# A change to a kernel

A Trainium2 kernel in Tile for eight cores. Each change is traced through the code before it is run; then its result is given, and at the end why.

## The reference

~~~python
import numpy as np
import jax
import jax.numpy as jnp
def _softmax(x, axis=-1):
    return jax.nn.softmax(x, axis=axis)
def _gelu(x):
    return jax.nn.gelu(x, approximate=True)
def _silu(x):
    return jax.nn.silu(x)
def _sigmoid(x):
    return jax.nn.sigmoid(x)
def _layernorm(x, axis=-1, eps=1e-5):
    m = jnp.mean(x, axis=axis, keepdims=True)
    v = jnp.var(x, axis=axis, keepdims=True)
    return (x - m) / jnp.sqrt(v + eps)
def _scatter_add(tgt, idx, src, axis=0):
    return tgt.at[idx].add(src)
def _segment_sum(src, seg, n):
    return jax.ops.segment_sum(src, seg, n)
kernel_name = 'mk_adj_preln_d2_adj_64_eb52b3'
def setup_float32(seed: int = 0):
    np.random.seed(seed)
    _w = jnp.asarray
    def _rec_inputs():
        import jax
        import jax.numpy as jnp
        _gk = jax.random.key(0)
        x = -0.006082 + 1.001 * jax.random.normal(jax.random.fold_in(_gk, 1), (128, 128, 64), jnp.float32)
        _a = jax.random.bernoulli(jax.random.fold_in(_gk, 2), 0.0625, (128, 128, 128))
        _a = jnp.logical_or(_a, jnp.swapaxes(_a, -1, -2))
        _a = jnp.logical_or(_a, jnp.eye(128, dtype=bool))
        _af = _a.astype(jnp.float32)
        _af = _af * jax.random.uniform(jax.random.fold_in(_gk, 3), (128, 128, 128), jnp.float32, 0.05, 4.42607)
        adj = _af
        return x, adj
    x, adj = _rec_inputs()
    def _L0_gnn_setup():
        import jax, jax.numpy as jnp
        import numpy as np
        key = jax.random.key(0)
        ks = jax.random.split(key, 6)
        B, N, F, H, O = (2, 512, 64, 192, 64)
        x = jax.random.normal(ks[0], (B, N, F), dtype=jnp.float32)
        adj = jax.random.normal(ks[1], (B, N, N), dtype=jnp.float32)
        W1 = jax.random.normal(ks[2], (2 * F, H), dtype=jnp.float32) * (1.0 / np.sqrt(2 * F))
        b1 = jax.random.normal(ks[3], (H,), dtype=jnp.float32) * 0.02
        W2 = jax.random.normal(ks[4], (H, O), dtype=jnp.float32) * (1.0 / np.sqrt(H))
        b2 = jax.random.normal(ks[5], (O,), dtype=jnp.float32) * 0.02
        return {'x': x, 'adj': adj, 'W1': W1, 'b1': b1, 'W2': W2, 'b2': b2}
    _L0_gnn_all = _L0_gnn_setup()
    _L0_gnn_in = {k: v for k, v in _L0_gnn_all.items() if k in ('W1', 'b1', 'W2', 'b2', )}
    del _L0_gnn_all
    def _L1_gnn_setup():
        import jax, jax.numpy as jnp
        import numpy as np
        B, N, F_IN, F_OUT = (32, 2048, 64, 64)
        key = jax.random.key(0)
        k1, k2, k3 = jax.random.split(key, 3)
        vertices = jax.random.normal(k1, (B, N, F_IN), dtype=jnp.float32)
        g_mat = jax.random.uniform(k2, (B, N, N), dtype=jnp.float32)
        W = jax.random.normal(k3, (F_OUT, F_IN), dtype=jnp.float32) * (1.0 / np.sqrt(F_IN))
        return {'vertices': vertices, 'g_mat': g_mat, 'W': W}
    _L1_gnn_all = _L1_gnn_setup()
    _L1_gnn_in = {k: v for k, v in _L1_gnn_all.items() if k in ('W', )}
    del _L1_gnn_all
    return {
        "x": x,
        "adj": adj,
        "L0_gnn_W1": _L0_gnn_in["W1"],
        "L0_gnn_b1": _L0_gnn_in["b1"],
        "L0_gnn_W2": _L0_gnn_in["W2"],
        "L0_gnn_b2": _L0_gnn_in["b2"],
        "L1_gnn_W": _L1_gnn_in["W"],
    }
def reference_float32(x, adj, L0_gnn_W1, L0_gnn_b1, L0_gnn_W2, L0_gnn_b2, L1_gnn_W):
    import jax
    import jax.numpy as jnp
    def _L0_gnn_ref(x, adj, W1, b1, W2, b2):
        import jax, jax.numpy as jnp
        import numpy as np
        F = x.shape[-1]
        mask = (adj > 0.0).astype(x.dtype)
        W1a, W1b = (W1[:F], W1[F:])
        xj_proj = x @ W1a
        diff = x[:, :, None, :] - x[:, None, :, :]
        h = jax.nn.relu(xj_proj[:, :, None, :] + diff @ W1b + b1)
        hm = jnp.einsum('bjkh,bjk->bjh', h, mask)
        deg = jnp.sum(mask, axis=-1)
        return hm @ W2 + deg[..., None] * b2
    def _L1_gnn_ref(vertices, g_mat, W):
        import jax, jax.numpy as jnp
        import numpy as np
        B, N, F_IN, F_OUT = (32, 2048, 64, 64)
        agg = jnp.einsum('bnm,bmf->bnf', g_mat, vertices)
        out = jnp.einsum('bnf,of->bno', agg, W)
        return out
    h = jnp.maximum(_layernorm(x, axis=-1), 0.0)
    x = x + _L0_gnn_ref(h, adj, L0_gnn_W1, L0_gnn_b1, L0_gnn_W2, L0_gnn_b2)
    h = jnp.maximum(_layernorm(x, axis=-1), 0.0)
    x = x + _L1_gnn_ref(h, adj, L1_gnn_W)
    return x
_drawn_inputs = setup_float32
def setup_float32(seed=0):
    import zlib
    import numpy as np
    out = dict(_drawn_inputs(seed))
    spreads = {}
    factors = {}
    for name, (base, spread) in spreads.items():
        noise = np.random.default_rng([zlib.crc32(name.encode()), seed]).standard_normal(out[name].shape)
        drawn = base * np.exp(spread * noise) if base else spread * noise
        out[name] = jnp.asarray(drawn.astype(out[name].dtype))
    for name, factor in factors.items():
        out[name] = (out[name] * factor).astype(out[name].dtype)
    return out
def setup_inputs():
    return {k: jnp.asarray(v).astype(jnp.bfloat16) for k, v in setup_float32(0).items()}
def reference(**inputs):
    out = reference_float32(**{k: v.astype(jnp.float32) for k, v in inputs.items()})
    return jax.tree.map(lambda v: v.astype(jnp.bfloat16), out)
~~~

## The kernel

This version passes the check below.

~~~python
from contextlib import ExitStack
import concourse.bass as bass
from concourse import mybir
from concourse.masks import make_identity, make_upper_triangular
BF = mybir.dt.bfloat16
F32 = mybir.dt.float32
ALU = mybir.AluOpType
ACTF = mybir.ActivationFunctionType
ENG = mybir.EngineType
NG = 16
NP = 8
F = 64
H = 192
T0 = 19
EB = 128
NON = 512.0
GROUPS = [[0], [1, 2], [3, 4], [5, 6], [7]]
SLOTG = [[0], [1, 2], [3, 4], [5, 6, 7]]
POOLT = ()
STEP = 1600.0
LAG = 3
FBP = 5
XH = T0 // 2
CHUNKS = ["A0", "B0", "A1", "B1", "XA", "XB", "L"]
LAST = ["A0", "A1", "XA", "L", "B0", "B1", "XB"]
def input_shard_spec():
    s = ("core_a", "core_b", "hbm")
    return {"x": (s, None, None), "adj": (s, None, None)}
def kernel(tc, ins, outs):
    nc = tc.nc
    x, adj, out = ins["x"], ins["adj"], outs[0]
    w1, b1, w2, b2, wl1 = (ins[k] for k in ("L0_gnn_W1", "L0_gnn_b1", "L0_gnn_W2", "L0_gnn_b2", "L1_gnn_W"))
    mm = nc.tensor.matmul
    kw = dict(skip_group_check=True)
    act = nc.scalar.activation
    dve, pool = nc.vector, nc.gpsimd
    with ExitStack() as es:
        cst = es.enter_context(tc.sbuf_pool(name="cst", bufs=1))
        wk = es.enter_context(tc.sbuf_pool(name="wk", bufs=2))
        wk3 = es.enter_context(tc.sbuf_pool(name="wk3", bufs=3))
        ev = es.enter_context(tc.sbuf_pool(name="ev", bufs=4))
        pg = es.enter_context(tc.psum_pool(name="pg", bufs=2))
        pa = es.enter_context(tc.psum_pool(name="pa", bufs=1))
        pm = es.enter_context(tc.psum_pool(name="pm", bufs=3))
        A = cst.tile([128, NG, 128], BF, name="A")
        X = cst.tile([128, NG, F], BF, name="X")
        W1 = cst.tile([128, 2, H], BF, name="W1")
        W2t = cst.tile([128, F], BF, name="W2t")
        W2bd = cst.tile([128, 128], BF, name="W2bd")
        Wn = cst.tile([128, 128], BF, name="Wn")
        b22 = cst.tile([128, 256], BF, name="b22")
        b1b = cst.tile([128, 448], BF, name="b1b")
        h2s = [cst.tile([128, 192], BF, name=f"h2_{k}") for k in range(3)]
        b1T = cst.tile([128, 256], BF, name="b1T")
        W2x = cst.tile([128, F], BF, name="W2x")
        RC = cst.tile([128, 448], BF, name="RC")
        RN = cst.tile([128, 448], BF, name="RN")
        LP = cst.tile([128, 512], BF, name="LP")
        b1r = cst.tile([128, H], BF, name="b1r")
        VC = cst.tile([128, 128], BF, name="VC")
        ident = cst.tile([128, 128], BF, name="ident")
        tri = cst.tile([128, 128], BF, name="tri")
        stri = cst.tile([128, 128], BF, name="stri")
        trb = cst.tile([128, 128], BF, name="trb")
        iot = cst.tile([128, EB], F32, name="iot")
        iob = cst.tile([128, EB], F32, name="iob")
        o128 = cst.tile([128, 128], BF, name="o128")
        epsc = cst.tile([128, 1], F32, name="epsc")
        zero = cst.tile([128, 1], F32, name="zero")
        wz = cst.tile([128, 128], BF, name="wz")
        warm = cst.tile([128, 1], F32, name="warm")
        mhalf = cst.tile([128, NG], F32, name="mhalf")
        m128 = cst.tile([128, 128], BF, name="m128")
        one = cst.tile([128, 1], BF, name="one")
        S1 = cst.tile([128, H], BF, name="S1")
        W1bT = cst.tile([128, 256], BF, name="W1bT")
        WTbd = cst.tile([128, 128], BF, name="WTbd")
        XR = cst.tile([128, NG, F], F32, name="XR")
        adjT = cst.tile([128, NG * 128], BF, name="adjT")
        RK = cst.tile([128, NG * 128], BF, name="RK")
        mk = cst.tile([128, NG * 128], BF, name="mk")
        mvx = cst.tile([128, NG, 2], F32, name="mvx")
        rsx = cst.tile([128, NG], F32, name="rsx")
        mks = cst.tile([128, NG * 128], BF, name="mks")
        nem = cst.tile([128, NG * 128], BF, name="nem")
        ones = cst.tile([128, 128], BF, name="ones")
        t0c = cst.tile([128, 1], F32, name="t0c")
        offs = cst.tile([128, 2, NG], F32, name="offs")
        offb = cst.tile([128, NG], BF, name="offb")
        E8 = [cst.tile([128, 8, 2, F], BF, name=f"E8_{p}") for p in range(NP - 1)]
        E8 += [cst.tile([128, 8, F], BF, name=f"E8_{NP - 1}{g}") for g in range(2)]
        def adj_load(eng, a, b):
            eng.dma_start(out=A[:, a:b, :], in_=adj[a:b].rearrange("g j k -> j g k"))
        def x_load(eng, a, b):
            eng.dma_start(out=X[:, a:b, :], in_=x[a:b].rearrange("g j f -> j g f"))
        def gcols(g, n=1):
            return slice(g * 128, (g + n) * 128)
        clock = {"now": 0.0, "pool": 4000.0}
        def on_pool(ns):
            clock["pool"] = max(clock["pool"], clock["now"]) + ns
            return clock["pool"] + 400.0
        def layernorm_stats(xin, n, tag, quick=None):
            st = wk3.tile([128, n, 6], F32, name=f"st{tag}")
            mv = wk3.tile([128, n, 2], F32, name=f"mv{tag}")
            for g in range(n):
                dve.bn_stats(out=st[:, g, :], in_=xin[:, g, :])
            for g in range(n):
                dve.bn_aggr(out=mv[:, g, :], in_=st[:, g, :])
            rs = wk3.tile([128, n], F32, name=f"rs{tag}")
            if quick is not None:
                act(rs[:], mv[:, :, 1], ACTF.Sqrt, bias=epsc[:])
                dve.tensor_tensor(quick[:], xin, mv[:, :, 0:1].broadcast_to([128, 2, F]), op=ALU.subtract)
                dve.reciprocal(rs[:], rs[:])
            else:
                pool.tensor_scalar(rs[:], mv[:, :, 1], 1e-5, None, op0=ALU.add)
                pool.tensor_tensor(rs[:], rs[:], mhalf[:, 0:n], op=ALU.pow)
            return mv, rs
        def ranks(grp):
            g0, n = 2 * grp[0], 2 * len(grp)
            c = gcols(g0, n)
            yield "P"
            pt = pm.tile([128, n * 128], BF, name="pt", tag="mp")
            for g in range(n):
                nc.tensor.transpose(pt[:, gcols(g)], A[:, g0 + g, :], ident[:])
            yield "E"
            if g0:
                act(adjT[:, c], pt[:], ACTF.Copy)
                yield "E"
            dve.tensor_scalar(mk[:, c], adjT[:, c] if g0 else pt[:], 0.0, None, op0=ALU.is_gt)
            yield "P"
            pr = pm.tile([128, n * 128], F32, name="pr", tag="mp")
            mm(pr[:], lhsT=trb[:], rhs=mk[:, c], start=True, stop=True)
            yield "E"
            act(RK[:, c], pr[:], ACTF.Copy, bias=NON)
            if not g0:
                yield "E"
                act(adjT[:, c], pt[:], ACTF.Copy)
            yield "E"
            dve.tensor_scalar(mks[:, c], RK[:, c], float(T0), None, op0=ALU.is_lt)
        def degrees(g0, n):
            yield "P"
            pd = pm.tile([128, n], F32, name="pd", tag="mp")
            for g in range(n):
                mm(pd[:, g : g + 1], lhsT=mk[:, gcols(g0 + g)], rhs=one[:], start=(g == 0), stop=True, **kw)
            yield "E"
            ov = wk.tile([128, n], BF, name="ov")
            dve.tensor_scalar(ov[:], pd[:], float(-T0), 0.0, op0=ALU.add, op1=ALU.max)
            yield "P"
            pf = pm.tile([128, 2, n], F32, name="pf", tag="mp")
            mm(pf[:, 0, :], lhsT=stri[:], rhs=ov[:], start=True, stop=True, **kw)
            mm(pf[:, 1, :], lhsT=tri[:], rhs=ov[:], start=False, stop=True, **kw)
            yield "E"
            act(offs[:, :, g0 : g0 + n], pf[:], ACTF.Copy)
            pool.tensor_copy(offb[:, g0 : g0 + n], offs[:, 0, g0 : g0 + n])
        def overflow_edges(grp, lohi, lob, res, pfx="", RK=RK):
            g0, n = 2 * grp[0], 2 * len(grp)
            pl = cst if pfx else wk
            yield "P"
            pk = pm.tile([128, n * 128], BF, name="pk", tag="mp")
            for g in range(n):
                nc.tensor.transpose(pk[:, gcols(g)], RK[:, gcols(g0 + g)], ident[:])
            yield "E"
            rkN = pl.tile([128, n, 128], BF, name=pfx + "rkN")
            act(rkN[:].rearrange("p g k -> p (g k)"), pk[:], ACTF.Copy)
            jl = pl.tile([128, n, EB], BF, name=pfx + "jl")
            jh = pl.tile([128, n, EB], BF, name=pfx + "jh")
            J = pl.tile([128, n, EB], BF, name=pfx + "J")
            for g in range(n):
                for k, t in ((0, jl), (1, jh)):
                    pool.tensor_scalar(t[:, g, :], iot[:], lohi[:, k, g0 + g : g0 + g + 1], None, op0=ALU.is_ge)
                pool.tensor_tensor(J[:, g, :], jl[:, g, :], jh[:, g, :], op=ALU.subtract)
                wake = on_pool(1480)
                yield "E"
            yield wake + 1200.0
            yield "P"
            pj = pm.tile([128, n * 128], BF, name="pj", tag="mp")
            for g in range(n):
                nc.tensor.transpose(pj[:, gcols(g)], J[:, g, :], ident[:])
            yield "E"
            JT = pl.tile([128, n, 128], BF, name=pfx + "JT")
            act(JT[:].rearrange("p g j -> p (g j)"), pj[:], ACTF.Copy)
            yield "P"
            pq = pm.tile([128, n, EB], F32, name="pq", tag="mp")
            for g in range(n):
                mm(pq[:, g, :], lhsT=rkN[:, g, :], rhs=J[:, g, :], start=(g == 0), stop=False, **kw)
                mm(pq[:, g, :], lhsT=lob[:, g0 + g : g0 + g + 1].broadcast_to([128, 128]), rhs=J[:, g, :], start=False, stop=True, **kw)
            yield "E"
            K = pl.tile([128, n, EB], BF, name=pfx + "K")
            dve.tensor_tensor(K[:], pq[:], iob[:].unsqueeze(1).broadcast_to([128, n, EB]), op=ALU.is_equal)
            for i, p in enumerate(grp):
                res[p] = (J, JT, K, 2 * i)
        def moments(g0, n, quick=False):
            yield "E"
            st = wk.tile([128, n, 6], F32, name="sta")
            for g in range(0, n, 2):
                if g:
                    yield "E"
                m = min(g + 2, n)
                for u in range(g, m):
                    dve.bn_stats(out=st[:, u, :], in_=X[:, g0 + u, :])
                for u in range(g, m):
                    dve.bn_aggr(out=mvx[:, g0 + u, :], in_=st[:, u, :])
            c = slice(g0, g0 + n)
            if quick:
                act(rsx[:, c], mvx[:, c, 1], ACTF.Sqrt, bias=epsc[:])
                yield "E"
                dve.reciprocal(rsx[:, c], rsx[:, c])
                return
            pool.tensor_scalar(rsx[:, c], mvx[:, c, 1], 1e-5, None, op0=ALU.add)
            pool.tensor_tensor(rsx[:, c], rsx[:, c], mhalf[:, 0:n], op=ALU.pow)
            on_pool(900)
        def nodes(p, res, pfx="", X=X, mvx=mvx, rsx=rsx):
            pl = cst if pfx else wk3
            yield "E"
            u = slice(2 * p, 2 * p + 2)
            hn = pl.tile([128, 2, F], BF, name=pfx + "hn")
            if p > 1:
                xm = pl.tile([128, 2, F], F32, name="xma")
                pool.tensor_tensor(xm[:], X[:, u, :], mvx[:, u, 0:1].broadcast_to([128, 2, F]), op=ALU.subtract)
                pool.tensor_tensor(hn[:], xm[:], rsx[:, u].unsqueeze(2).broadcast_to([128, 2, F]), op=ALU.mult)
                yield on_pool(800)
            else:
                for g in range(2):
                    dve.tensor_scalar(hn[:, g, :], X[:, 2 * p + g, :], mvx[:, 2 * p + g, 0:1], rsx[:, 2 * p + g : 2 * p + g + 1], op0=ALU.subtract, op1=ALU.mult)
            yield "P"
            ph = pm.tile([128, 128], BF, name="ph", tag="mp")
            nc.tensor.transpose(ph[:], hn[:].rearrange("p g f -> p (g f)"), ident[:])
            def bias():
                pc = pm.tile([128, 448], F32, name="pc", tag="mp")
                mm(pc[:], lhsT=m128[:], rhs=b1b[:], start=True, stop=False)
                return pc
            late = p >= 3
            pc = bias() if p == 0 and not pfx else None
            yield "E"
            hT = pl.tile([128, 128], BF, name=pfx + "hT")
            dve.tensor_scalar(hT[:], ph[:], 0.0, None, op0=ALU.max)
            yield "P"
            if late:
                pc = pm.tile([128, 448], F32, name="pc", tag="mp")
                mm(pc[:], lhsT=hT[:], rhs=RC[:], start=True, stop=True)
            else:
                pc = pc or bias()
                mm(pc[:], lhsT=hT[:], rhs=RC[:], start=False, stop=True)
            yield "E"
            C = pl.tile([128, 448], BF, name=pfx + "C")
            if late:
                dve.tensor_tensor(C[:], pc[:], b1b[:], op=ALU.subtract)
            else:
                act(C[:], pc[:], ACTF.Copy)
            d = res.setdefault(p, {})
            d["C"], d["hT"] = C, hT
            if not pfx:
                yield "P"
                pat = pm.tile([128, 512], F32, name="pat", tag="mp")
                for b in range(4):
                    mm(pat[:, gcols(b)], lhsT=LP[:, gcols(b)], rhs=hT[:], start=True, stop=True, **kw)
                yield "E"
                aT = pl.tile([128, 512], BF, name="aT")
                act(aT[:], pat[:], ACTF.Copy)
                d["aT"] = aT
            yield "P"
            pan = pm.tile([128, 448], F32, name="pan", tag="mp")
            mm(pan[:], lhsT=hT[:], rhs=RN[:], start=True, stop=True)
            yield "E"
            AN = pl.tile([128, 448], BF, name=pfx + "AN")
            act(AN[:], pan[:], ACTF.Copy)
            if not pfx:
                ra = pl.tile([128, 512], BF, name="ra")
                dve.tensor_scalar(ra[:], aT[:], -1.0, 0.0, op0=ALU.mult, op1=ALU.min)
                d["ra"] = ra
            d["AN"] = AN
        def overflow_add(p, ovf, nd, acc, pfx=""):
            J, JT, K, o = ovf[p]
            C, AN = nd[p]["C"], nd[p]["AN"]
            pl = cst if pfx else wk
            yield "P"
            pe = pm.tile([128, 384], F32, name="pe", tag="mp")
            for g in range(2):
                mm(pe[:, gcols(g)], lhsT=C[:, gcols(g)], rhs=K[:, o + g, :], start=(g == 0), stop=False, **kw)
                mm(pe[:, gcols(g)], lhsT=AN[:, gcols(g)], rhs=J[:, o + g, :], start=False, stop=True, **kw)
            for M, oh in ((C, K), (AN, J)):
                for g in range(2):
                    mm(pe[:, 256:384], lhsT=M[:, 256 + 64 * g : 384 + 64 * g], rhs=oh[:, o + g, :], start=False, stop=(M is AN and g == 1), **kw)
            yield "E"
            RO = pl.tile([128, 384], BF, name=pfx + "RO")
            act(RO[:], pe[:], ACTF.Relu, scale=-1.0)
            yield "P"
            py = pm.tile([128, 256], F32, name="py", tag="mp")
            mm(py[:, 0:64], lhsT=RO[:, 0:128], rhs=W2t[:], start=True, stop=False, **kw)
            mm(py[:, 64:128], lhsT=RO[:, 128:256], rhs=W2t[:], start=False, stop=False, **kw)
            mm(py[:, 0:128], lhsT=RO[:, 256:384], rhs=W2bd[:], start=False, stop=True, **kw)
            late = p >= 3
            mm(py[:, 128:256], lhsT=nd[p]["hT"][:], rhs=VC[:], start=False, stop=late, **kw)
            if not late:
                mm(py[:], lhsT=o128[:], rhs=b22[:], start=False, stop=True, **kw)
            yield "E"
            YD = pl.tile([128, 256], BF, name=pfx + "YD")
            if late:
                dve.tensor_tensor(YD[:], py[:], b22[:], op=ALU.add)
            else:
                act(YD[:], py[:], ACTF.Copy)
            Y = YD[:, 0:128]
            if pfx:
                yield "P"
                fa = pm.tile([128, 128], F32, name="fa", tag="mp")
                for g in range(2):
                    mm(fa[:, g * F : (g + 1) * F], lhsT=JT[:, o + g, :], rhs=Y[:, g * F : (g + 1) * F], start=(g == 0), stop=True, **kw)
                yield "E"
                dve.tensor_tensor(acc[p], fa[:].rearrange("p (g f) -> p g f", g=2), acc[p], op=ALU.add)
            else:
                nd[p]["YD"] = YD
        def overflow_sum(p, ovf, nd, acc):
            JT, o = ovf[p][1], ovf[p][3]
            YD, rz = nd[p]["YD"], nd[p]["rz"]
            yield nd[p]["rzt"]
            yield "P"
            late = p in based
            a = pm.tile([128, 128], F32, name="late", tag="mp") if late else None
            for g in range(2):
                o1, o2 = slice(g * F, (g + 1) * F), slice(128 + g * F, 128 + (g + 1) * F)
                t, first = (a[:, o1], g == 0) if late else target(p, g)
                mm(t, lhsT=JT[:, o + g, :], rhs=YD[:, o1], start=first, stop=False, **kw)
                mm(t, lhsT=mks[:, gcols(2 * p + g)], rhs=YD[:, o2], start=False, stop=False, **kw)
                mm(t, lhsT=rz[:, gcols(2 * g)], rhs=W2t[:], start=False, stop=False, **kw)
                mm(t, lhsT=rz[:, gcols(2 * g + 1)], rhs=W2bd[:, 0:64], start=False, stop=late, **kw)
            if late:
                yield "E"
                to_base(p, a)
        def empties(grp):
            c = gcols(2 * grp[0], 2 * len(grp))
            yield "P"
            pn = pm.tile([128, 256 * len(grp)], F32, name="pn", tag="mp")
            mm(pn[:], lhsT=ones[:], rhs=mk[:, c], start=True, stop=True)
            yield "E"
            act(nem[:, c], pn[:], ACTF.Relu, bias=t0c[:], scale=-1.0)
        def empty_slots(p, nd):
            yield "E"
            rz = wk3.tile([128, 512], BF, name="rz")
            v = [t.rearrange("p (g a j) -> p g a j", g=2, a=2) for t in (rz[:], nd[p]["ra"][:])]
            n = nem[:, gcols(2 * p, 2)].rearrange("p (g j) -> p g j", g=2).unsqueeze(2).broadcast_to([128, 2, 2, 128])
            pool.tensor_tensor(v[0], v[1], n, op=ALU.mult)
            nd[p]["rz"], nd[p]["rzt"] = rz, on_pool(1200)
        def run(gen):
            for _ in gen:
                pass
        mx = []
        def fallback_count():
            allo = cst.tile([128, 1], F32, name="allo")
            dve.tensor_reduce(allo[:], offs[:, 1, :], axis=mybir.AxisListType.X, op=ALU.max)
            mxi = cst.tile([128, 1], mybir.dt.int32, name="mxi")
            dve.tensor_copy(mxi[:], allo[:])
            mx.append(mxi)
        def fallback():
            m = nc.values_load(mx[0][127:128, 0:1], min_val=0, max_val=128 * 128)
            with tc.If(m > EB, preferred_fallthrough_block=False):
                lohi = cst.tile([128, 2, 2], F32, name="lohi")
                lob = cst.tile([128, 2], BF, name="lob")
                fX = cst.tile([128, 2, F], BF, name="fX")
                fst = cst.tile([128, 2, 6], F32, name="fst")
                fmv = cst.tile([128, 2, 2], F32, name="fmv")
                frs = cst.tile([128, 2], F32, name="frs")
                fRK = cst.tile([128, 256], BF, name="fRK")
                fS = cst.tile([128, 2, F], F32, name="fS")
                RKg = RK[:].rearrange("p (g j) -> p g j", g=NG)
                with tc.For_i(0, NG, 2) as g:
                    two = bass.ds(g, 2)
                    dve.tensor_copy(lohi[:], offs[:, :, two])
                    dve.tensor_copy(fX[:], X[:, two, :])
                    for u in range(2):
                        dve.bn_stats(out=fst[:, u, :], in_=fX[:, u, :])
                        dve.bn_aggr(out=fmv[:, u, :], in_=fst[:, u, :])
                    pool.tensor_scalar(frs[:], fmv[:, :, 1], 1e-5, None, op0=ALU.add)
                    pool.tensor_tensor(frs[:], frs[:], mhalf[:, 0:2], op=ALU.pow)
                    dve.tensor_copy(fRK[:].rearrange("p (g j) -> p g j", g=2), RKg[:, two, :])
                    dve.memset(fS[:], 0.0)
                    with tc.For_i(EB, m, EB):
                        dve.tensor_scalar(lohi[:], lohi[:], float(-EB), None, op0=ALU.add)
                        dve.tensor_copy(lob[:], lohi[:, 0, :])
                        fo, fn = {}, {}
                        run(overflow_edges([0], lohi, lob, fo, "f", fRK))
                        run(nodes(0, fn, "f", fX, fmv, frs))
                        run(overflow_add(0, fo, fn, {0: fS[:]}, "f"))
                    dve.tensor_tensor(XR[:, two, :], XR[:, two, :], fS[:], op=ALU.add)
        def to_base(p, a):
            xr = XR[:, 2 * p : 2 * p + 2, :]
            dve.tensor_tensor(xr, a[:].rearrange("p (g f) -> p g f", g=2), xr, op=ALU.add)
        def tail(p, cc):
            xr = XR[:, 2 * p : 2 * p + 2, :]
            yield "E"
            last = p == NP - 1
            xm = wk3.tile([128, 2, F], F32, name="xm")
            mv, rs = layernorm_stats(xr, 2, "b", xm if last else None)
            h2 = h2s[p % 3]
            if not last:
                pool.tensor_tensor(xm[:], xr, mv[:, :, 0:1].broadcast_to([128, 2, F]), op=ALU.subtract)
                yield on_pool(1300) + 900.0
                yield "E"
            dve.scalar_tensor_tensor(h2[:].rearrange("p (a f) -> p a f", f=F)[:, 0:3:2, :], xm[:], 0.0, rs[:].unsqueeze(2).broadcast_to([128, 2, F]), op0=ALU.max, op1=ALU.mult)
            yield "P"
            pg2 = pm.tile([128, 128], F32, name="pg2", tag="mp")
            for g in range(2):
                mm(pg2[:], lhsT=h2[:, 64 * g : 64 * g + 128], rhs=adjT[:, gcols(2 * p + g)], start=(g == 0), stop=(g == 1))
            yield "E"
            agT = wk3.tile([128, 128], BF, name="agT")
            act(agT[:], pg2[:], ACTF.Copy)
            yield "P"
            po = pm.tile([128, 128], F32, name="po", tag="mp")
            mm(po[:], lhsT=agT[:], rhs=WTbd[:], start=True, stop=True, **kw)
            yield "E"
            y = cst.tile([128, 2, F], BF, name=f"y{p}")
            dve.tensor_tensor(y[:], po[:].rearrange("p (g f) -> p g f", g=2), xr, op=ALU.add)
            cc.remote_dma_broadcast_einops(E8[p][:], y[:], remote_sem=cc.sems[p], repeat="R p g f -> S p R g f")
        def tail_last(g, cc):
            xr = XR[:, NG - 2 + g, :]
            yield "E"
            dve.tensor_tensor(xr, acc[NP - 1, g][:, g * F : (g + 1) * F], xr, op=ALU.add)
            st = wk.tile([128, 6], F32, name="st1")
            mv = wk.tile([128, 2], F32, name="mv1")
            dve.bn_stats(out=st[:], in_=xr)
            dve.bn_aggr(out=mv[:], in_=st[:])
            yield "E"
            rs = wk.tile([128, 1], F32, name="rs1")
            act(rs[:], mv[:, 1:2], ACTF.Sqrt, bias=epsc[:])
            xm = wk.tile([128, F], F32, name="xm1")
            dve.tensor_scalar(xm[:], xr, mv[:, 0:1], 0.0, op0=ALU.subtract, op1=ALU.max)
            yield "E"
            dve.reciprocal(rs[:], rs[:])
            h2 = wk.tile([128, F], BF, name="h21")
            dve.tensor_scalar(h2[:], xm[:], rs[:], None, op0=ALU.mult)
            yield "P"
            pg2 = pm.tile([64, 128], F32, name="pg2", tag="mp")
            mm(pg2[:], lhsT=h2[:], rhs=adjT[:, gcols(NG - 2 + g)], start=True, stop=True)
            yield "E"
            agT = wk.tile([64, 128], BF, name="agT1")
            act(agT[:], pg2[:], ACTF.Copy)
            yield "P"
            po = pm.tile([128, F], F32, name="po", tag="mp")
            mm(po[:], lhsT=agT[:], rhs=WTbd[0:64, 0:64], start=True, stop=True, **kw)
            yield "E"
            y = cst.tile([128, F], BF, name=f"y{NP - 1}{g}")
            dve.tensor_tensor(y[:], po[:], xr, op=ALU.add)
            cc.remote_dma_broadcast_einops(E8[NP - 1 + g][:], y[:], remote_sem=cc.sems[NP - 1 + g], repeat="R p f -> S p R f")
        G = {}
        gdone = {}
        of_pair = {p: gi for gi, grp in enumerate(GROUPS) for p in grp}
        slotg = {p: gi for gi, grp in enumerate(SLOTG) for p in grp}
        def slot(gi, t):
            grp = SLOTG[gi]
            n = 256 * len(grp)
            if gi not in G:
                G[gi] = wk.tile([128, T0, n], BF, name="G")
            rk = RK[:, 256 * grp[0] : 256 * grp[0] + n]
            (pool if gi and t in POOLT else dve).tensor_scalar(G[gi][:, t, :], rk, float(t), None, op0=ALU.is_equal)
            gdone[gi] = t + 1
        def slots_upto(gi, t):
            for u in range(gdone.get(gi, 0), t):
                slot(gi, u)
        acc, nd, ovf, based = {}, {}, {}, set()
        def gather(p, ch):
            gi = slotg[p]
            slots_upto(gi, {"0": 8, "1": 16, "A": 2 * XH, "B": 2 * XH, "L": T0}[ch[-1]])
            j0 = 256 * SLOTG[gi].index(p)
            C = nd[p]["C"]
            gp = pg.tile([128, 8, 128], F32, name="gp")
            px = None
            def gsl(g, u, m):
                return G[gi][:, u : u + m, j0 + g * 128 : j0 + (g + 1) * 128]
            def halves(dst, g, u, m):
                cx = C[:, 256 + 128 * g : 320 + 128 * g]
                for k in range(2):
                    mm(dst(k), lhsT=cx, rhs=gsl(g, u + k * XH, m), start=True, stop=True, **kw)
            if ch == "L":
                for g in range(2):
                    mm(gp[:, 4 * g : 4 * g + 3, :], lhsT=C[:, gcols(g)], rhs=gsl(g, 16, 3), start=True, stop=True, **kw)
                for g in range(2):
                    halves(lambda k: gp[64 * k : 64 * k + 64, 4 * g + 3, :], g, 8, 1)
                px = pm.tile([128, 128], F32, name="px", tag="mp")
                for g in range(2):
                    mm(px[64 * g : 64 * g + 64, :], lhsT=C[:, 256 + 128 * g : 320 + 128 * g], rhs=gsl(g, T0 - 1, 1), start=True, stop=True, **kw)
            elif ch[0] == "X":
                for u in (0, 4):
                    halves(lambda k: gp[64 * k : 64 * k + 64, u : u + 4, :], "AB".index(ch[1]), u, 4)
            else:
                g, t0 = "AB".index(ch[0]), 8 * int(ch[1])
                for u in (0, 4):
                    mm(gp[:, u : u + 4, :], lhsT=C[:, gcols(g)], rhs=gsl(g, t0 + u, 4), start=True, stop=True, **kw)
            return gp, px
        def evac(p, ch, gp):
            gp, px = gp
            if (p, ch) == (NP - 1, LAST[-1]):
                Et = [ev.tile([128, 4, 128], BF, name="Eh") for _ in range(2)]
                for k, e in enumerate(Et):
                    act(e[:], gp[:, 4 * k : 4 * k + 4, :], ACTF.Copy)
                return Et, None
            Et = ev.tile([128, 8, 128], BF, name="E")
            act(Et[:], gp[:], ACTF.Copy)
            return Et, px
        def slotmax(p, ch, Et):
            Et, Rm = Et
            aT = nd[p]["aT"]
            if isinstance(Et, list):
                R = [ev.tile([128, 4, 128], BF, name="Rh") for _ in range(2)]
                for e, r in zip(Et, R):
                    dve.tensor_tensor(r[:], e[:], aT[:, gcols(3)].unsqueeze(1).broadcast_to([128, 4, 128]), op=ALU.max)
                return R, None
            R = ev.tile([128, 8, 128], BF, name="R")
            if ch == "L":
                a4 = aT[:].rearrange("p (a j) -> p a j", a=4)
                R4, E4 = (t[:].rearrange("p (g u) j -> p g u j", g=2)[:, :, 0:3, :] for t in (R, Et))
                dve.tensor_tensor(R4, E4, a4[:, 0:4:2, :].unsqueeze(2).broadcast_to([128, 2, 3, 128]), op=ALU.max)
                dve.tensor_tensor(R[:, 3:8:4, :], Et[:, 3:8:4, :], a4[:, 1:4:2, :], op=ALU.max)
            else:
                b = {"A": 0, "B": 2}.get(ch[0], 1 if ch == "XA" else 3)
                dve.tensor_tensor(R[:], Et[:], aT[:, gcols(b)].unsqueeze(1).broadcast_to([128, 8, 128]), op=ALU.max)
            return R, Rm
        def lastmax(p, px):
            aT = nd[p]["aT"]
            Rm = wk.tile([128, 128], BF, name="Rm")
            for g in range(2):
                h = slice(64 * g, 64 * g + 64)
                dve.tensor_tensor(Rm[h, :], px[h, :], aT[h, gcols(2 * g + 1)], op=ALU.max)
            return Rm
        def target(p, g):
            k = p if p < NP - 1 else (p, g)
            first = k not in acc
            if first:
                acc[k] = pa.tile([128, 128], F32, name="acc", tag="acc") if k in (p, (p, 0)) else pm.tile([128, 128], F32, name="accB", tag="mp")
            return acc[k][:, g * F : (g + 1) * F], first
        def slotsum(p, ch, R):
            R, Rm = R
            for u in range(8):
                if ch == "L":
                    g, w = u // 4, W2x if u % 4 == 3 else W2t
                elif ch[0] == "X":
                    g, w = "AB".index(ch[1]), W2x
                else:
                    g, w = "AB".index(ch[0]), W2t
                t, first = target(p, g)
                mm(t, lhsT=R[u // 4][:, u % 4, :] if isinstance(R, list) else R[:, u, :], rhs=w[:], start=first, stop=False, **kw)
            if Rm is not None and p < NP - 1:
                mm(acc[p][:], lhsT=Rm[:], rhs=W2bd[:], start=False, stop=False, **kw)
            elif Rm is not None:
                for g in range(2):
                    mm(target(p, g)[0], lhsT=Rm[:], rhs=W2bd[:, g * F : (g + 1) * F], start=False, stop=False, **kw)
        def keep_busy(n):
            wp = pa.tile([128, 128], F32, name="wp", tag="acc")
            for _ in range(n):
                mm(wp[:], lhsT=wz[:], rhs=wz[:], start=True, stop=True, **kw)
        order = {ENG.PE, ENG.Activation, ENG.DVE, ENG.Pool}
        with tc.collective(replica_groups=[list(range(8))], shared_outs=[e[:] for e in E8], sems=len(E8)) as cc, tc.manual_schedule(engines=order):
            adj_load(nc.sync, 0, 2)
            x_load(nc.scalar, 0, 2)
            for d, eng in ((0, nc.sync), (64, nc.scalar)):
                eng.dma_start(out=W1[d : d + 64, :, :], in_=w1[:, :].rearrange("(a f) h -> f a h", a=2))
            make_identity(nc, ident[:])
            make_upper_triangular(nc, tri[:])
            dve.memset(wz[:], 0.0)
            keep_busy(18)
            dve.memset(zero[:], 0.0)
            dve.memset(epsc[:], 1e-5)
            dve.memset(Wn[:], 0.0)
            for t in (RC, LP):
                dve.memset(t[:], 0.0)
            act(warm[:], zero[:], ACTF.Sqrt, bias=epsc[:])
            nc.sync.dma_start(out=b1r[:], in_=b1[:].unsqueeze(0).broadcast_to([128, H]))
            adj_load(nc.sync, 2, 6)
            x_load(nc.sync, 2, 6)
            nc.sync.dma_start(out=W2t[:], in_=w2[0:128, :])
            for d in (0, 64):
                nc.sync.dma_start(out=W2x[d : d + 64, :], in_=w2[128:192, :])
            x_load(nc.sync, 6, 16)
            nc.sync.dma_start(out=b22[:, 0:128].rearrange("p (a f) -> p a f", a=2), in_=b2[:].unsqueeze(0).unsqueeze(0).broadcast_to([128, 2, F]))
            for d in (0, 64):
                nc.sync.dma_start(out=Wn[d : d + 64, d : d + 64], in_=wl1[:, :])
            adj_load(nc.sync, 6, 10)
            adj_load(nc.sync, 10, 16)
            dve.tensor_tensor(stri[:], tri[:], ident[:], op=ALU.subtract)
            dve.scalar_tensor_tensor(trb[:], ident[:], -NON, stri[:], op0=ALU.mult, op1=ALU.add)
            pool.memset(m128[:], -1.0 / 128.0)
            pool.memset(mhalf[:], -0.5)
            pool.memset(b1b[:, 320:384], 0.0)
            def upto(gen, k):
                for _ in range(k):
                    next(gen, None)
            rg, lg, ng = ranks(GROUPS[0]), moments(0, 2, True), nodes(0, nd)
            upto(rg, 1)
            upto(rg, 1)
            keep_busy(4)
            upto(rg, 2)
            keep_busy(8)
            for g in range(2):
                h = slice(64 * g, 64 * g + 64)
                pool.tensor_copy(b1b[:, gcols(g)], b1r[:, 0:128])
                pool.tensor_copy(b1b[:, 256 + 128 * g : 320 + 128 * g], b1r[:, 128:H])
            def rc(g):
                h = slice(64 * g, 64 * g + 64)
                act(RC[h, gcols(g)], W1[h, 1, 0:128], ACTF.Copy)
                act(RC[h, 256 + 128 * g : 320 + 128 * g], W1[h, 1, 128:H], ACTF.Copy)
            upto(lg, 2)
            upto(rg, 1)
            rc(0)
            rc(1)
            run(lg)
            upto(ng, 2)
            dve.tensor_tensor(S1[:], W1[:, 0, :], W1[:, 1, :], op=ALU.add)
            slots_upto(0, 2)
            upto(ng, 1)
            keep_busy(2)
            upto(ng, 2)
            slots_upto(0, 4)
            for g in range(2):
                h = slice(64 * g, 64 * g + 64)
                dve.tensor_copy(LP[h, gcols(2 * g)], S1[h, 0:128])
                dve.tensor_copy(LP[h, gcols(2 * g + 1)].rearrange("p (a f) -> p a f", a=2), S1[h, 128:H].unsqueeze(1).broadcast_to([64, 2, 64]))
            run(rg)
            pool.memset(RN[:], 0.0)
            pool.memset(o128[:], 1.0 / 128.0)
            pool.memset(one[:], 1.0)
            pool.memset(ones[:], 1.0)
            pool.memset(t0c[:], float(T0))
            for g in range(2):
                h = slice(64 * g, 64 * g + 64)
                pool.tensor_scalar(RN[h, gcols(g)], S1[h, 0:128], -1.0, None, op0=ALU.mult)
                pool.tensor_scalar(RN[h, 256 + 128 * g : 320 + 128 * g], S1[h, 128:H], -1.0, None, op0=ALU.mult)
            pool.iota(iot[:], pattern=[[1, EB]], base=0, channel_multiplier=0, allow_small_or_imprecise_dtypes=True)
            pool.iota(iob[:], pattern=[[1, EB]], base=T0, channel_multiplier=0, allow_small_or_imprecise_dtypes=True)
            pool.memset(W2bd[:], 0.0)
            pool.memset(VC[:], 0.0)
            for d in (0, 64):
                pool.tensor_copy(W2bd[d : d + 64, d : d + 64], W2x[d : d + 64, :])
            for t in h2s:
                pool.memset(t[:], 0.0)
            pool.dma_start(out=XR[:], in_=x.rearrange("g j f -> j g f"))
            slots_upto(0, 4)
            upto(ng, 2)
            upto(ng, 1)
            slots_upto(0, 8)
            def weights():
                yield "P"
                pw = pm.tile([128, 640], BF, name="pw", tag="mp")
                nc.tensor.transpose(pw[:, 384:512], b1r[:, 0:128], ident[:])
                nc.tensor.transpose(pw[0:64, 512:640], b1r[:, 128:H], ident[:])
                nc.tensor.transpose(pw[:, 0:128], W1[:, 1, 0:128], ident[:])
                nc.tensor.transpose(pw[0:64, 128:256], W1[:, 1, 128:H], ident[:])
                nc.tensor.transpose(pw[:, 256:384], Wn[:], ident[:])
                yield "E"
                act(W1bT[:, 0:128], pw[:, 0:128], ACTF.Copy)
                act(W1bT[0:64, 128:256], pw[0:64, 128:256], ACTF.Copy)
                act(WTbd[:], pw[:, 256:384], ACTF.Copy)
                dve.tensor_copy(b1T[:, 0:128], pw[:, 384:512])
                dve.tensor_copy(b1T[0:64, 128:256], pw[0:64, 512:640])
                yield "P"
                pv = pm.tile([128, 2, F], F32, name="pv", tag="mp")
                for k, wT in enumerate((W1bT, b1T)):
                    mm(pv[:, k, :], lhsT=wT[:, 0:128], rhs=W2t[:], start=(k == 0), stop=False, **kw)
                    mm(pv[:, k, :], lhsT=wT[0:64, 128:256], rhs=W2bd[0:64, 0:64], start=False, stop=True, **kw)
                yield "E"
                dve.tensor_tensor(b22[:, 128:256].rearrange("p (a f) -> p a f", a=2), pv[:, 1:2, :].broadcast_to([128, 2, F]), b22[:, 0:128].rearrange("p (a f) -> p a f", a=2), op=ALU.add)
                for d in (0, 64):
                    act(VC[d : d + 64, d : d + 64], pv[d : d + 64, 0, :], ACTF.Copy, scale=-1.0)
            side = []
            done = set()
            begun = set()
            def both(a, b):
                yield from a
                yield from b
            def add(key, gen, *needs):
                side.append([key, gen, None, needs])
            def ready(st):
                if not all(k in done for k in st[3]):
                    return None
                if st[2] is None:
                    st[2] = next(st[1])
                while isinstance(st[2], float) and st[2] <= clock["now"]:
                    st[2] = next(st[1])
                return st[2]
            def advance(st):
                st[2] = next(st[1], None)
                if st[2] is None:
                    side.remove(st)
                    done.add(st[0])
            def force(*keys):
                for st in list(side):
                    if st[0] in keys and st in side:
                        force(*st[3])
                        ready(st)
                        while st in side:
                            advance(st)
            def phase(ph, limit):
                k = 0
                tails = 0
                for st in list(side):
                    if k == limit:
                        break
                    if ready(st) == ph:
                        if st[0][0] == "t" and st[0] not in begun:
                            if tails:
                                continue
                            tails = 1
                            begun.add(st[0])
                        advance(st)
                        k += 1
            add("l1", moments(2, 2, True))
            add("r1", ranks(GROUPS[1]))
            add("n1", nodes(1, nd), "l1")
            side.append(["n0", ng, "P", ()])
            add("d0", degrees(0, 2))
            add("e0", overflow_edges(GROUPS[0], offs, offb, ovf), "d0")
            add("w", weights())
            add("q0", empties(GROUPS[0]), "e0")
            add("l2", moments(4, 2), "n0")
            add("d1", degrees(2, 4), "r1")
            add("e1", overflow_edges(GROUPS[1], offs, offb, ovf), "d1")
            add("r2", ranks(GROUPS[2]), "n1", "d1")
            add("d2", degrees(6, 4), "r2")
            add("q1", empties(GROUPS[1]), "a0")
            add("q2", empties(GROUPS[2]), "r2", "a1")
            add("e2", overflow_edges(GROUPS[2], offs, offb, ovf), "d2", "e1", "a0")
            flow = [(p, ch) for p in range(NP) for ch in (CHUNKS if p < NP - 1 else LAST)]
            N = len(flow)
            nchk = len(CHUNKS)
            gp, Et, R = {}, {}, {}
            sums = {}
            for k in range(N):
                sums.setdefault(k + (LAG if k <= N - nchk else LAG - 1), []).append(k)
            for i in range(N + LAG - 1):
                p, c = divmod(i, nchk)
                clock["now"] = STEP * i
                if i < N:
                    gi = of_pair[p]
                    if c == 0:
                        if p:
                            force(f"n{p}", *[f"r{of_pair[q]}" for q in SLOTG[slotg[p]]])
                        if p == 2:
                            add("r3", ranks(GROUPS[3]), "d2")
                            add("r4", ranks(GROUPS[4]), "r3")
                            add("d3", degrees(10, NG - 10), "r4")
                            add("q3", empties(GROUPS[3]), "r3", "a3")
                            add("q4", empties(GROUPS[4]), "r4", "a4")
                        if p == FBP:
                            fallback()
                            done.add("fb")
                        add(f"o{p}", overflow_add(p, ovf, nd, acc), f"e{gi}", f"n{p}", "w")
                        add(f"a{p}", overflow_sum(p, ovf, nd, acc), f"o{p}", f"s{p}", f"z{p}")
                        add(f"z{p}", empty_slots(p, nd), f"n{p}", f"q{gi}")
                        if 0 < p < NP - 1:
                            side.insert(0, [f"n{p + 1}", nodes(p + 1, nd), None, ("l2" if p == 1 else f"m{p + 1}",)])
                            if 1 < gi < len(GROUPS) - 1 and GROUPS[gi][0] == p:
                                add(f"e{gi + 1}", overflow_edges(GROUPS[gi + 1], offs, offb, ovf), "d3", f"e{gi}", f"a{p - 1}")
                    if c == 3 and 1 <= p < NP - 2:
                        add(f"m{p + 2}", moments(2 * p + 4, 2))
                    if p == FBP - 1 and c == 2:
                        force("d3")
                        fallback_count()
                    gp[i] = gather(*flow[i])
                if i < N:
                    phase("P", 3)
                to_do = []
                for j in sums.get(i, []):
                    q, d = divmod(j, nchk)
                    slotsum(*flow[j], R.pop(j))
                    if d == 0:
                        done.add(f"s{q}")
                    if q == NP - 1 and d in (3, nchk - 1):
                        force(f"a{q}")
                        g = int(d > 3)
                        side.insert(0, [f"t{q}{g}", tail_last(g, cc), None, ("fb",)])
                    elif d == nchk - 1:
                        k = len([st for st in side if st[0][0] in "nt"])
                        side.insert(k, [f"t{q}", tail(q, cc), None, ("fb", f"a{q}", f"t{q - 3}") if q > 2 else ("fb", f"a{q}", "w")])
                        to_do.append(q)
                if i >= N:
                    phase("P", 3)
                if i < N:
                    Et[i] = evac(*flow[i], gp.pop(i))
                if 1 <= i <= N:
                    R[i - 1] = slotmax(*flow[i - 1], Et.pop(i - 1))
                for q in to_do:
                    to_base(q, acc[q])
                    based.add(q)
                if i < N and Et[i][1] is not None:
                    Et[i] = Et[i][0], lastmax(p, Et[i][1])
                if p == 0:
                    slots_upto(0, 16 if c == 0 else T0)
                phase("E", 99)
                if i < N:
                    si = slotg[p]
                    grp = SLOTG[si]
                    if gdone[si] < T0:
                        slots_upto(si, min(T0, gdone[si] + 4))
                    elif si + 1 < len(SLOTG) and all(f"r{of_pair[q]}" in done for q in SLOTG[si + 1]):
                        k = (p - grp[0]) * nchk + c + 1
                        slots_upto(si + 1, min(gdone.get(si + 1, 0) + 4, -(-T0 * k // (nchk * len(grp)))))
            while side:
                clock["now"] += STEP
                phase("P", 3)
                phase("E", 99)
            ov = out.rearrange("(r g) j f -> j r g f", r=8)
            for k, e in enumerate(E8):
                cc.wait_inc(cc.sems[k], 16, acquire=[e[:]])
                if k < NP - 1:
                    for g in range(2):
                        nc.sync.dma_start(out=ov[:, :, 2 * k + g, :], in_=e[:, :, g, :])
                else:
                    nc.sync.dma_start(out=ov[:, :, NG - 1 - NP + k, :], in_=e[:])
~~~

## The check

Each version is built for the chip and then run in the instruction-level simulator with its race detector on. The run must end, and the outputs must be finite and agree with the reference within bounds. A version can fail by a data race, a semaphore race, a deadlock, NaN or inf, wrong values, a read of memory that it has not written, or a refusal by the build. The simulator fills memory that was never written with NaN and refuses most reads of bytes that still belong to an earlier tile. Tile gives a tile its slot at its first write; tiles of one tag take their slots in the order in which the code first writes them, while other ready work may be reordered; a deadlock over slots is found when the kernel is built.

## Change 1, to the kernel above

~~~diff
--- before.py
+++ after.py
@@ -775,14 +775,14 @@
                     Et[i] = evac(*flow[i], gp.pop(i))
                 if 1 <= i <= N:
                     R[i - 1] = slotmax(*flow[i - 1], Et.pop(i - 1))
-                for q in to_do:
-                    to_base(q, acc[q])
-                    based.add(q)
+                based.update(to_do)
                 if i < N and Et[i][1] is not None:
                     Et[i] = Et[i][0], lastmax(p, Et[i][1])
                 if p == 0:
                     slots_upto(0, 16 if c == 0 else T0)
                 phase("E", 99)
+                for q in to_do:
+                    to_base(q, acc[q])
                 if i < N:
                     si = slotg[p]
                     grp = SLOTG[si]
~~~

### Trace

1. The diff has two hunks in the main loop.
 - Hunk a replaces `to_base(q, acc[q])` plus `based.add(q)`, before `phase("E", 99)`, with `based.update(to_do)`. It touches the Python set `based`.
 - Hunk b issues `to_base(q, acc[q])` after `phase("E", 99)`. It touches `XR[:, 2q:2q+2, :]` in SBUF and the `acc` PSUM tile (pool pa, tag "acc", bufs 1). Operands, shapes and pools are unchanged.

2. Hunk a: does `overflow_sum` see a wrong `based`? It reads `late = p in based` after resuming from its `"P"` yield, so only in a P phase or in `force`. With i<N, `phase("P", 3)` precedes the slotsum loop, and no P phase runs between the old and new positions. The next reader is in the following iteration, after `to_base`. A late sum adds its own tile to XR in fp32, in any order. This closes.

3. Hunk b, PSUM: could the next `acc` take the slot before the delayed read? Pair q's last chunk is k=7q+6, summed at i=7q+9. The next pair's first `slotsum` is k=7q+7, at i=7q+10, one iteration later. The delayed `to_base` is still issued before the next first write, so the one-slot pool does not form a cycle. Inside the E phase no printed line allocates tag "acc". The read is the same DVE PSUM-plus-SBUF add, with one PSUM input, which the Trainium skill allows.

4. Hunk b, XR: who reads XR inside `phase("E", 99)`? `tail(q)` does: after its first `yield "E"` it runs `layernorm_stats(xr, 2, "b", ...)` and, for a pair that is not last, a Pool subtract of `xr` into `xm`. It is inserted into `side` in the slotsum loop of the very iteration that fills `to_do`, with needs `("fb", f"a{q}", f"t{q - 3}")` for q>2. Nothing in those needs stands for `to_base`. Question: can the needs all be met in that same E phase?

5. First trips. q=0 has its last sum at i=9, q=1 at 16, q=2 at 23, q=3 at 30. `done.add("fb")` happens at p=5, c=0, i=35. For these four the tail cannot start in the same iteration, so `to_base` comes first. For q=4, i=37, "fb" is done but t1 is not: t0 and t1 can start only from i=35, one new tail per phase, and each needs a pool delay and several more E and P stages. This closes too.

6. Middle trip, q=5, i=44. t2 can begin about i=37. Its stages are E, a wait of about 2600 ns or two steps, E, P, E, P, E, ending near i=41 to 43. a5 needs s5 (i=38), o5 and z5, which are likely finished by then. A same-iteration start is probable but depends on the limit of three P items.

7. Last tail of this kind, q=6, i=51. "fb" is done. t3 can begin soon after i=35 and has many iterations to finish. `n6` is forced at i=42, and o6 needs two P and two E stages, with e3 queued since p=3. z6 adds about 1600 ns of modelled pool delay. s6 is added at i=6·7+3=45. a6 then needs one P phase among i=46 to 51, where `phase("P", 3)` precedes the slotsum loop. Because 6 is not yet in `based`, a6 ends in that single P stage and is marked done. At i=51 the tail is inserted near the front, `ready` returns "E", and `advance` issues the statistics and `xm` at once.

8. Consequence. For that pair XR still holds only x from `pool.dma_start(out=XR[:], ...)`. `bn_stats`, `rs` and `xm` come from x without layer 0's message sum. `to_base` follows in program order on DVE, and the later `y = po + xr` uses the updated XR. So h2 is relu(layernorm(x)) in place of relu(layernorm(x+L0)), and it is multiplied by adjacency sums over many neighbours: an error of the order of the output. All values are finite.

9. Is it a race instead? The stats and Pool read of XR and the later DVE write are tracked by Tile, which orders the write after the reads. It is an ordered read of the old value. XR is initialised, so neither a NaN nor an unwritten read arises.

10. The remaining place: pair 7 uses `tail_last`, which adds `acc` itself and never enters `to_do`. It is unaffected.

11. The forecast is wrong values: tail 6, and probably tail 5, should normalise XR before the message sum is added. The only escape would be a5 and a6 both finishing after their pair's last slotsum, which the stage counts make unlikely. The build and synchronisation should stay sound.

Verdict before the run: it gives wrong values (chance of passing: 5 in 100).

### Result

The version gave wrong values.

~~~text
AssertionError: relative error 2.337331e-01 > 2e-2
assert 0.2337331441374945 < 0.02
~~~

## Trying a fix

Steps 7 and 8 name the fault: `relative error 2.337331e-01` against 2e-2 matches a `tail` normalising XR before `to_base`. Its needs lack that add. A key `b{q}`, set after `to_base`, supplies the missing order and keeps the add behind the E phase.

~~~diff
--- before.py
+++ after.py
@@ -768,5 +768,5 @@
                     elif d == nchk - 1:
                         k = len([st for st in side if st[0][0] in "nt"])
-                        side.insert(k, [f"t{q}", tail(q, cc), None, ("fb", f"a{q}", f"t{q - 3}") if q > 2 else ("fb", f"a{q}", "w")])
+                        side.insert(k, [f"t{q}", tail(q, cc), None, ("fb", f"a{q}", f"b{q}", f"t{q - 3}" if q > 2 else "w")])
                         to_do.append(q)
                 if i >= N:
@@ -784,4 +784,5 @@
                 for q in to_do:
                     to_base(q, acc[q])
+                    done.add(f"b{q}")
                 if i < N:
                     si = slotg[p]
~~~

No tail can now issue `layernorm_stats` before its pair's `to_base`; the earliest start is the next iteration's E phase. Every pair that gets a tail also enters `to_do`, so the key always arrives. The new risk is a shifted interleaving: tail 6 starts at i=52, near `accB`, which holds one of the three "mp" slots. Each tail stage still reads its own tile in a following E phase, so a slot cycle looks unlikely. Chance of passing: 90 in 100.

The patched version passed the check.

The pass confirms that giving the tail a need for its pair's base addition is enough in the simulator (not run on a chip); it does not show whether pair 5, pair 6 or both had started early. The patch cures the fault and keeps the addition behind the E phase. It gives up only the same-iteration tail start, as the first kernel had it. Inserting the tail after that phase is another place.

## Why change 1 failed

The deciding rule comes from the code: with tracked dependencies, a read sees what was issued before it, and `phase` issues whatever its keys allow. Before the change no key was needed, because `to_base` stood ahead of the only E phase that could start the tail in that iteration. The wrong order is in the program itself, so a chip would also give wrong values (not run).

The trace in hindsight. The forecast was right. Step 4 decided it by seeing that the needs of the tail must stand for `to_base`; steps 7 and 8 followed it to the values. Recounted: last sums at 7q+9, "fb" at i = 35, s5 at 38, s6 at 45, the tail's pool wait 1300 + 400 + 900 = 2600 ns. One statement is false: step 11's "only escape". The tail's needs also name `t{q - 3}`, so an unfinished t2 or t3 would hold tail 5 or 6 back as well, and so would another tail begun first in that E phase, because `phase` starts one new tail at a time. Step 8's "only x" assumes that the `tc.If(m > EB` arm is not taken, which no line settles. Steps 6 and 7 estimated when a5, a6, t2 and t3 finish without tracing the P limit of three. The failing result and the pass of the patched version, which adds only the missing key, settle that at least one early tail occurred, but not which pair. The trace named no second fault, and none showed.

To carry over. When a write is moved past a scheduler phase in a hand-ordered kernel, list the generators that the phase can start or resume and that touch the written data, and check that a need key or the order of issue places each of them after that write, for late trips as well as early ones.
